# A change to a kernel

A Trainium2 kernel in Tile. Each change is traced through the code before it is run; then its result is given, and at the end why.

## The inputs

From the reference program:

~~~python
kernel_name = 'mk_adj_seq_d2_adj_512_4fa527'
~~~

The reference program's inputs, by name, type and shape:

~~~text
x: float32 [2708, 512]
adj: int32 [2708, 2708]
L0_gnn_Wq: float32 [512, 512]
L0_gnn_bq: float32 [512]
L0_gnn_Wk: float32 [512, 512]
L0_gnn_bk: float32 [512]
L0_gnn_Wv: float32 [512, 512]
L0_gnn_bv: float32 [512]
L0_gnn_Wo: float32 [512, 512]
L0_gnn_bo: float32 [512]
L0_gnn_W1: float32 [2048, 512]
L0_gnn_b1: float32 [2048]
L0_gnn_W2: float32 [512, 2048]
L0_gnn_b2: float32 [512]
L0_gnn_ln1_g: float32 [512]
L0_gnn_ln1_b: float32 [512]
L0_gnn_ln2_g: float32 [512]
L0_gnn_ln2_b: float32 [512]
L1_gnn_Wq: float32 [512, 512]
L1_gnn_bq: float32 [512]
L1_gnn_Wk: float32 [512, 512]
L1_gnn_bk: float32 [512]
L1_gnn_Wv: float32 [512, 512]
L1_gnn_bv: float32 [512]
L1_gnn_Wo: float32 [512, 512]
L1_gnn_bo: float32 [512]
L1_gnn_W1: float32 [2048, 512]
L1_gnn_b1: float32 [2048]
L1_gnn_W2: float32 [512, 2048]
L1_gnn_b2: float32 [512]
L1_gnn_ln1_g: float32 [512]
L1_gnn_ln1_b: float32 [512]
L1_gnn_ln2_g: float32 [512]
L1_gnn_ln2_b: float32 [512]
~~~

## The kernel

This version passes the check below. Parts that the changes do not touch are left out, as marked.

~~~python
from contextlib import ExitStack
import concourse.bass as bass
import concourse.tile as tile
from concourse import mybir
from concourse.masks import make_identity
from concourse._compat import with_exitstack
F32 = mybir.dt.float32
I32 = mybir.dt.int32
U16 = mybir.dt.uint16
BF16 = mybir.dt.bfloat16
AF = mybir.ActivationFunctionType
ALU = mybir.AluOpType
AX = mybir.AxisListType
PSUM = bass.MemoryType.PSUM
DRAM = bass.MemoryType.DRAM
P = 128
DM = 512
NH = 8
DK = DM // NH
FF = 2048
NC = DM // P
NP = NH // 2
NFC = FF // P
TB = 512
KB = 512
# ... lines 26 to 28 left out
SAFE = 60.0
LIST = 24
SEG = 247
Q4 = 32
CAPS = (22, 14, 13, 12, 12, 11, 11, 10, 10, 9, 9, 9, 9, 8, 8, 8, 7, 7, 7, 6, 5, 3)
SLOTS = 2
QB = 3
# ... lines 36 to 49 stand in the diff
    N = x.shape[0]
    NT = (N + P - 1) // P
    NKB = (N + KB - 1) // KB
    blocks = [(b, min(TB, N - b)) for b in range(0, N, TB)]
    const = ctx.enter_context(tc.tile_pool(name="const", bufs=1))
    big = ctx.enter_context(tc.tile_pool(name="big", bufs=1))
    dram = ctx.enter_context(tc.tile_pool(name="dram", bufs=1, space=DRAM))
# ... lines 57 to 64 left out
    def chunked(ap):
        return ap.rearrange("(c p) n -> p c n", p=P)
# ... lines 67 to 70 left out
    def project(w, srcT):
        kT = big.tile([P, NP, N], F32, tag="kT", name="kT")
        v = big.tile([P, NT, DM], F32, tag="v", name="v")
        with tc.tile_pool(name="pw", bufs=1) as pw, tc.tile_pool(
            name="px", bufs=3
        ) as px, tc.tile_pool(name="pp", bufs=4, space=PSUM) as pp:
            xs = {}
            def load(i):
                b, bw = blocks[i]
                xs[i] = px.tile([P, NC, TB], F32, tag="xg", name="xg")
                nc.sync.dma_start(out=xs[i][:, :, :bw], in_=chunked(srcT)[:, :, b : b + bw])
            load(0)
            wt = {}
            for n in ("Wk", "Wq", "Wv"):
                wt[n] = pw.tile([P, NC, DM], F32, tag=n, name=n)
                nc.sync.dma_start(out=wt[n], in_=chunked(w[n]))
            bk = pw.tile([P, NC], F32, name="bk")
            nc.sync.dma_start(out=bk, in_=w["bk"])
            bq = pw.tile([P, NC], F32, name="bq")
            nc.sync.dma_start(out=bq, in_=w["bq"])
            bv = spread(pw, w["bv"], "bv")
            for i, (b, bw) in enumerate(blocks):
                if i + 1 < len(blocks):
                    load(i + 1)
                xg = xs.pop(i)
                for m in range(NC):
                    ps = pp.tile([P, TB], F32, tag="ps", name="ps")
                    for c in range(NC):
                        nc.tensor.matmul(
                            ps[:, :bw],
# ... lines 101 to 105 left out
                    nc.scalar.activation(
                        kT[:, m, b : b + bw], ps[:, :bw], AF.Identity, bias=bk[:, m : m + 1]
                    )
                qs = px.tile([P, NC, TB], F32, tag="qs", name="qs", bufs=2)
                for m in range(NC):
                    ps = pp.tile([P, TB], F32, tag="ps", name="ps")
                    for c in range(NC):
                        nc.tensor.matmul(
                            ps[:, :bw],
                            wt["Wq"][:, c, m * P : (m + 1) * P],
# ... lines 116 to 119 left out
                    nc.vector.tensor_scalar(
                        qs[:, m, :bw], ps[:, :bw], bq[:, m : m + 1], DK**-0.5, ALU.add, ALU.mult
                    )
                nc.sync.dma_start(out=chunked(qT_d)[:, :, b : b + bw], in_=qs[:, :, :bw])
                for t0 in range(0, bw, P):
                    r = min(P, bw - t0)
                    ps = pp.tile([P, TB], F32, tag="ps", name="ps")
                    for c in range(NC):
                        nc.tensor.matmul(
                            ps[:r, :DM],
# ... lines 130 to 134 left out
                    nc.vector.tensor_tensor(v[:r, (b + t0) // P, :], ps[:r, :DM], bv[:r], ALU.add)
        return kT, v
    def attend(kT, v):
        with tc.tile_pool(name="aq", bufs=2) as aq, tc.tile_pool(
            name="am", bufs=2
        ) as am, tc.tile_pool(name="asc", bufs=4) as asc, tc.tile_pool(
            name="apt", bufs=6
        ) as apt, tc.tile_pool(name="asm", bufs=4) as asm, tc.tile_pool(
            name="ps_s", bufs=2, space=PSUM
        ) as ps_s, tc.tile_pool(name="ps_t", bufs=2, space=PSUM) as ps_t, tc.tile_pool(
            name="ps_c", bufs=2, space=PSUM
        ) as ps_c:
            ready = {}
            def prepare(t):
                q0, r = t * P, min(P, N - t * P)
                qt = aq.tile([P, NP, P], F32, tag="qt", name="qt")
                nc.sync.dma_start(out=qt[:, :, :r], in_=chunked(qT_d)[:, :, q0 : q0 + r])
                aj = am.tile([P, N], I32, tag="aj", name="aj", bufs=1)
                nc.sync.dma_start(out=aj[:r], in_=adj[q0 : q0 + r, :])
                mk = am.tile([P, N], F32, tag="mk", name="mk")
                nc.vector.tensor_scalar(mk[:r], aj[:r], 0.0, NEG, ALU.is_equal, ALU.mult)
# ... lines 156 to 161 left out
            def scores(t, j):
# ... lines 163 to 168 left out
                for c in range(NKB):
                    k0, kw = c * KB, min(KB, N - c * KB)
                    ps = ps_s.tile([P, 2, KB], F32, tag="ps", name="ps")
# ... lines 172 to 207 left out
            def weigh(t, j, s, rb, ct):
# ... lines 209 to 250 left out
                for g in range(0, NT, 4):
                    now = flip(g)
# ... lines 253 to 259 left out
            def finish(t, j, s, rb, ct):
                weigh(t, j, s, rb, ct)
                if j == NP - 1:
                    q0, r = t * P, min(P, N - t * P)
                    nc.sync.dma_start(out=chunked(cT_d)[:, :, q0 : q0 + r], in_=ct[:, :, :r])
# ... lines 265 to 276 left out
    def feed_forward(w, src, dst, dstT):
        w1 = big.tile([P, NC, FF], F32, tag="kT", name="w1")
        w2 = big.tile([P, NFC, DM], F32, tag="v", name="w2")
        with tc.tile_pool(name="fw", bufs=1) as fw, tc.tile_pool(
            name="fx", bufs=2
        ) as fx, tc.tile_pool(name="fh", bufs=NFC) as fh, tc.tile_pool(
            name="fs", bufs=4
        ) as fs, tc.tile_pool(name="ps_o", bufs=2, space=PSUM) as ps_o, tc.tile_pool(
            name="ps_t", bufs=2, space=PSUM
        ) as ps_t, tc.tile_pool(name="ps_f", bufs=3, space=PSUM) as ps_f:
            wo = fw.tile([P, NC, DM], F32, name="wo")
# ... lines 288 to 309 left out
            for f in range(0, NFC, 4):
                nc.sync.dma_start(
                    out=w2[:, f : f + 4, :], in_=chunked(w["W2"])[:, f : f + 4, :]
# ... lines 313 to 316 left out
            def norm(z, r, gain, shift):
# ... lines 318 to 325 left out
                nc.vector.tensor_scalar(
                    z[:r], z[:r], mv[:r, 0:1], rd[:r], ALU.subtract, ALU.mult
                )
                nc.vector.tensor_tensor(z[:r], z[:r], gain[:r], ALU.mult)
                nc.vector.tensor_tensor(z[:r], z[:r], shift[:r], ALU.add)
            def flip(z, r, to, t0):
# ... lines 332 to 334 left out
                nc.scalar.copy(to[:, :, t0 : t0 + r], tp[:, :, :r])
            def after_attention(i):
                b, bw = blocks[i]
                cg, xs = inputs.pop(i)
                hs = []
                for n, t0 in enumerate(range(0, bw, P)):
                    r = min(P, bw - t0)
                    ps = ps_o.tile([P, DM], F32, tag="po", name="po")
                    for c in range(NC):
                        nc.tensor.matmul(
                            ps[:r],
                            cg[:, c, t0 : t0 + r],
                            wo[:, c, :],
# ... lines 348 to 351 left out
                    nc.vector.tensor_tensor(h[:r], ps[:r], xs[n][:r], ALU.add)
                    norm(h, r, g1, e1)
                    hs.append(h)
                return hs
            def turn(i, hs):
                b, bw = blocks[i]
# ... lines 358 to 363 left out
            def hidden(i, hT):
                b, bw = blocks[i]
                fts = []
                for f in range(NFC):
                    ps = ps_f.tile([P, TB], F32, tag="pf", name="pf")
                    for c in range(NC):
                        nc.tensor.matmul(
                            ps[:, :bw],
                            w1[:, c, f * P : (f + 1) * P],
# ... lines 373 to 377 left out
                    nc.scalar.activation(ft[:, :bw], ps[:, :bw], AF.Relu, bias=b1[:, f : f + 1])
                    fts.append(ft)
                return fts
            def finish(i, hs, fts):
                b, bw = blocks[i]
                oT = None
                if dstT is not None:
                    oT = fx.tile([P, NC, TB], F32, tag="cg", name="oT")
                for n, t0 in enumerate(range(0, bw, P)):
                    r = min(P, bw - t0)
                    ps = ps_o.tile([P, DM], F32, tag="po", name="po")
                    for f in range(NFC):
                        nc.tensor.matmul(
                            ps[:r],
                            fts[f][:, t0 : t0 + r],
                            w2[:, f, :],
                            start=(f == 0),
                            stop=(f == NFC - 1),
                        )
                    z = fs.tile([P, DM], F32, tag="z", name="z", bufs=3)
                    nc.vector.tensor_tensor(z[:r], ps[:r], hs[n][:r], ALU.add)
                    norm(z, r, g2, e2)
                    nc.sync.dma_start(out=dst[b + t0 : b + t0 + r, :], in_=z[:r])
                    if oT is not None:
                        flip(z, r, oT, t0)
                if oT is not None:
                    nc.sync.dma_start(out=chunked(dstT)[:, :, b : b + bw], in_=oT[:, :, :bw])
            hs = after_attention(0)
            hT = turn(0, hs)
            for i in range(len(blocks)):
                more = i + 1 < len(blocks)
                if more:
# ... lines 410 to 412 left out
                if more:
                    hT = turn(i + 1, hs_next)
                finish(i, hs, fts)
                if more:
                    hs = hs_next
    for n, w in enumerate(layers):
        last = n == len(layers) - 1
        kT, v = project(w, xT if n == 0 else x1T_d)
# ... lines 421 to 427 stand in the diff
    LW = N - (NT - 1) * P
    NL = len(layers)
    assert len(CAPS) == NT and max(CAPS) < LIST
    by_hand = (
# ... lines 432 to 437 stand in the diff
    dram = ctx.enter_context(tc.tile_pool(name="dram", bufs=1, space=DRAM))
    wts = ctx.enter_context(tc.tile_pool(name="wts", bufs=1))
    rows = ctx.enter_context(tc.tile_pool(name="rows", bufs=1))
    small = ctx.enter_context(tc.tile_pool(name="small", bufs=4))
    dn = ctx.enter_context(tc.tile_pool(name="dn", bufs=2))
    ps_a = ctx.enter_context(tc.tile_pool(name="ps_a", bufs=1, space=PSUM))
    ps_f = ctx.enter_context(tc.tile_pool(name="ps_f", bufs=3, space=PSUM))
    ps = ctx.enter_context(tc.tile_pool(name="ps", bufs=3, space=PSUM))
    own = {}
    all_made = []
    at = None
    ident = const.tile([P, P], F32, name="ident")
    make_identity(nc, ident)
    ones = const.tile([P, P], F32, name="ones")
    nc.gpsimd.memset(ones, 1.0)
# ... lines 453 to 459 left out
    flags = const.tile([P, 4 + NL], F32, name="flags")
    nc.vector.memset(flags, 1.0)
    kv_d = [dram.tile([N, 2 * DM], F32, name=f"kv_d{n}") for n in range(NL)]
    q_d = [dram.tile([N, DM], F32, name=f"q_d{n}") for n in range(NL)]
    zT_d = [None] + [dram.tile([NT, P, NC, P], F32, name=f"zT_d{n}") for n in range(1, NL)]
    xb_d = [None] + [dram.tile([N, DM], F32, name=f"xb_d{n}") for n in range(1, NL)]
    rec_d = dram.tile([N, 2 * LIST], F32, name="rec_d")
    def chunked(ap):
        return ap.rearrange("(c p) n -> p c n", p=P)
# ... lines 469 to 480 stand in the diff
        nc.sync.dma_start(out=t, in_=w[name].to_broadcast([P, DM]))
        return t
    def given_column(w, name):
        t = small.tile([P, NC], F32, tag=name, name=name, bufs=1)
        nc.sync.dma_start(out=t, in_=w[name])
        return t
    def turned_row(col, name, scale):
        t = rows.tile([P, DM], F32, tag=name, name=name)
        dg = dn.tile([P, NC, P], F32, tag="row", name="dg", bufs=3)
        for c in range(NC):
            nc.vector.tensor_scalar(
                dg[:, c, :], ident, col[:, c : c + 1], scale, ALU.mult, ALU.mult
            )
        yield t
        pr = ps.tile([P, DM], F32, tag="g", name="pr")
        for c in range(NC):
            nc.tensor.matmul(pr[:, c * P : (c + 1) * P], ones, dg[:, c, :], start=True, stop=True)
        nc.vector.tensor_copy(t, pr)
    def project(xs, r, wm, name, other=False):
        o = (ps_f if other else ps).tile([P, DM], F32, tag="f" if other else "g", name=name)
# ... lines 501 to 511 left out
    def plus_rest(to, o, r, scale=None):
        for part in rest(o, r):
            if scale is None:
                nc.vector.tensor_tensor(to, part, to, ALU.add)
            else:
                nc.vector.scalar_tensor_tensor(to, part, scale, to, ALU.mult, ALU.add)
    def finish(steps):
        for _ in steps:
            pass
    def column(w, name):
        t = small.tile([P, NC], F32, tag=name, name=name, bufs=1)
# ... lines 523 to 526 left out
    def lists_of(pa):
# ... lines 528 to 566 left out
        by = pa.tile([P, LIST], F32, tag="by", name="by", bufs=1)
        nc.gpsimd.iota(
            by,
# ... lines 570 to 575 left out
        nc.gpsimd.affine_select(
            tri,
            ones,
# ... lines 579 to 585 left out
        def kept():
            t, tops = full.pop(0)
# ... lines 588 to 615 left out
        def counted():
# ... lines 617 to 654 left out
            while step < LIST:
                nxt = pa.tile([P, LIST], F32, tag=f"run{k}", name=f"run{k}", bufs=1)
# ... lines 657 to 673 left out
        def ranked(hot, before, half):
            at = pa.tile([P, NT], F32, tag="at", name="at", bufs=1)
            for h in range(2):
                ts = slice(h * half, (h + 1) * half)
                pr = ps_a.tile([P, DM], F32, tag=f"a{h}", name="pr")
# ... lines 679 to 686 left out
                nc.tensor.matmul(
                    pr[:, :w],
                    ones,
# ... lines 690 to 693 left out
                nc.vector.tensor_tensor(
                    hot[:, ts, :].rearrange("p t e -> p (t e)"),
                    hot[:, ts, :].rearrange("p t e -> p (t e)"),
                    pr[:, :w],
                    ALU.mult,
                )
                nc.vector.tensor_reduce(at[:, ts], hot[:, ts, :], AX.X, ALU.add)
# ... lines 701 to 712 left out
            for h in range(2):
# ... lines 714 to 726 left out
                nc.vector.tensor_scalar(who[:, :, 0, :], match, lane_no, None, ALU.mult)
                nc.vector.tensor_tensor(
# ... lines 729 to 731 left out
                    ALU.mult,
# ... lines 733 to 739 left out
                parts.append((one, who))
            return parts
        def inverted(parts):
            to = ps_a.tile([P, DM], F32, tag="a0", name="to")
            t = 0
            for one, who in parts:
                for i in range(NT // 2):
                    r = size(t)
                    nc.tensor.matmul(
                        to[:, : 2 * NT],
# ... lines 750 to 755 left out
            sums = pa.tile([P, 2 * NT], F32, tag="sums", name="sums", bufs=1)
            nc.vector.tensor_copy(sums, to[:, : 2 * NT])
            nc.vector.tensor_tensor(ident_i, sums[:, :NT], sums[:, NT:], ALU.add)
        return lists, counted, (ranked, inverted)
    def first(w, meanwhile):
        xg = []
        def load():
# ... lines 763 to 765 left out
            t = wts.tile([P, NC, XB], F32, tag=f"w1_{5 + i % 3}", name="xg")
            xg.append(t)
            step = bw if i else P
            for a in range(0, bw, step):
                nc.sync.dma_start(
                    out=t[:, :, a : a + step], in_=chunked(xT)[:, :, b + a : b + a + step]
                )
                yield
        def tokens(t, again):
            i, c0 = t * P // XB, t * P % XB
            if c0 == 0 and len(xg) < 2 * XBS:
                finish(load())
            xs = xg[i + again * XBS]
            return lambda c: xs[:, c, c0 : c0 + size(t)]
        wk = wts.tile([P, NC, DM], F32, tag="wk", name="wk")
        halves = load()
        next(halves)
        for c in range(NC):
            nc.sync.dma_start(out=wk[:, c, :], in_=chunked(w["Wk"])[:, c, :])
            if c == 0:
                cols = [given_column(w, "bk")]
        cols.append(given_column(w, "bq"))
        finish(halves)
        turning = turned_row(cols[0], "bk", 1.0)
        bk = next(turning)
        wv = matrix(w, "Wv", "wv")
# ... lines 792 to 802 stand in the diff
            kv = wts.tile([P, 2 * DM], F32, tag=f"w2_{5 + t % 3}", name="kvs")
            k = project(xs, r, wk, "k")
            if t == 0:
                finish(turning)
            if t < NT - 1:
                nc.vector.tensor_tensor(kv[:r, :DM], k[:r], bk[:r], ALU.add)
            v = project(xs, r, wv, "v", other=True)
            nc.scalar.copy(kv[:r, DM:], v[:r])
            if before:
                nc.scalar.dma_start(**before)
            before = dict(out=kv_d[0][t * P : t * P + r, :], in_=kv[:r])
            if t == 0:
                finish(load())
            while done < min(NT, 1 + LEAD * t):
                lists(done)
# ... lines 818 to 830 stand in the diff
            plus_rest(kv[:r, DM:], v, r)
            nc.scalar.dma_start(**before)
        return bq, wq, counts, placing, pa, tokens, last_keys
    def first_queries(bq, wq, counts, placing, pa, tokens, last_keys, meanwhile):
        nonlocal at
        ranked, inverted = placing
        made = []
        def evicted(t, q, qs):
            r = size(t)
            nc.vector.scalar_tensor_tensor(
                qs[:r, t % 2], q[:r], DK**-0.5, bq[:r], ALU.mult, ALU.add
            )
            plus_rest(qs[:r, t % 2], q, r, DK**-0.5)
        def written():
            t, qs = made.pop(0)
# ... lines 846 to 850 left out
                r = size(t + i)
                nc.sync.dma_start(out=q_d[0][(t + i) * P : (t + i) * P + r, :], in_=qs[:r, i])
        for t in range(NT):
            r = size(t)
            q = project(tokens(t, 1), r, wq, "q", other=t % 2 > 0)
            if t % 2 == 0 and made:
                written()
# ... lines 858 to 874 stand in the diff
                made.append((t, qs))
            if t == 0:
                held = q
            else:
                evicted(t, q, qs)
            if t in LISTS:
                i = 2 + 2 * LISTS.index(t)
                for g in order[i : i + 2]:
                    list_of(g)
            if t == OWN:
                zTs = [turned_own(g, xr) for g, xr in zip(order, xrs)]
# ... lines 886 to 891 stand in the diff
        all_made.append(True)
    def list_of(g):
        gather(listed[: size(g), g, :], rec_d, ident_i[: size(g), g : g + 1])
    def own_rows(g):
        r = size(g)
        xr = dn.tile([P, DM], F32, tag="row", name="xr", bufs=3)
        gather(xr[:r], x, ident_i[:r, g : g + 1])
        return xr
    def turned_own(g, xr):
        zT = dn.tile([P, NC, P], F32, tag="cT", name="zT", bufs=3)
        flip(xr, size(g), zT[:, :, : size(g)])
        return zT
    def own_query(g, zT, to, bq, wq):
        r = size(g)
        q = project(lambda c: zT[:, c, :r], r, wq, "q")
        nc.vector.scalar_tensor_tensor(to[:r], q[:r], DK**-0.5, bq[:r], ALU.mult, ALU.add)
        plus_rest(to[:r], q, r, DK**-0.5)
# ... lines 909 to 920 left out
    def checked():
        sc = at.tile([P, LIST, NH], F32, tag="sc", name="checks", bufs=2)
        sc = sc.rearrange("p s h -> p (s h)")
        longer, most, least = sc[:, :NT], sc[:, NT : NT + 1], sc[:, NT + 1 : NT + 3]
        nc.vector.memset(least, 0.0)
        for g in range(NT):
            nc.gpsimd.tensor_copy(longer[:, g : g + 1], minus[:, g, CAPS[g] : CAPS[g] + 1])
        nc.vector.tensor_reduce(most, longer, AX.X, ALU.max)
        nc.vector.tensor_scalar(flags[:, 1:2], most, 0.0, None, ALU.is_lt)
        nc.vector.tensor_reduce(least[:, 0:1], minus[:, : NT - 1, 0], AX.X, ALU.min)
        nc.vector.tensor_copy(least[:LW, 1:2], minus[:LW, NT - 1, 0:1])
        nc.vector.tensor_scalar(flags[:, 2:4], least, 0.0, None, ALU.is_equal)
    def fetch(n, to, table, g):
        r = size(g)
        if n == 0:
            gather(to[:r], table, ident_i[:r, g : g + 1])
        else:
            nc.sync.dma_start(out=to[:r], in_=table[g * P : g * P + r, :])
    def gather(to, table, s):
        return nc.gpsimd.indirect_dma_start(
            out=to,
# ... lines 942 to 947 left out
    def asked(n, g):
        r = size(g)
        if g in own:
            return own.pop(g)
# ... lines 952 to 961 left out
    class Tile:
# ... lines 963 to 967 left out
        def weights(self, kv, s0, c):
            r = self.r
            nc.vector.tensor_tensor(
# ... lines 971 to 973 left out
                ALU.mult,
            )
            nc.vector.tensor_reduce(
                self.sc[:r, s0 : s0 + c, :],
                kv[:r, :c, :DM].rearrange("p s (h d) -> p s h d", d=DK),
                AX.X,
                ALU.add,
            )
        def weigh(self, kv, s0, c):
# ... lines 983 to 990 left out
            to = self.acc[:r] if s0 == 0 else kv[:r, :, DM:]
            for i in range(1, c):
                for h in range(NH):
                    hd = slice(h * DK, (h + 1) * DK)
                    nc.scalar.activation(
                        to[:, i, hd],
# ... lines 997 to 1000 left out
            nc.vector.tensor_tensor(
                to[:, 0, :].rearrange("p (h d) -> p h d", d=DK),
                kv[:r, 0, DM:].rearrange("p (h d) -> p h d", d=DK),
                p[:r, s0, :].unsqueeze(2).to_broadcast([r, NH, DK]),
                ALU.mult,
# ... lines 1006 to 1010 left out
        def sums(self, peak):
            r, g, S, acc, wide = self.r, self.g, CAPS[self.g], self.acc, self.wide
            while wide > 1:
# ... lines 1014 to 1018 left out
            nc.vector.tensor_reduce(
                peak[:r, g : g + 1],
                self.sc[:r, :S, :].rearrange("p s h -> p (s h)"),
                AX.X,
# ... lines 1023 to 1025 left out
            su = small.tile([P, NH], F32, tag="su", name="su")
            nc.vector.tensor_reduce(
                su[:r], self.p[:r, :S, :].rearrange("p s h -> p h s"), AX.X, ALU.add
# ... lines 1029 to 1031 left out
        def divided(self):
            r = self.r
            cx = at.tile([P, DM], F32, tag="cx", name="cx", bufs=CXB)
# ... lines 1035 to 1041 left out
    written = [[] for _ in range(NL)]
    def rows_of_keys(n):
        if n == NL - 1 and not places:
            places.extend([None] * KVB + ["wk", "wv"])
        elif n < NL - 1 and all_made and not places:
            places.extend([None] * KVB + ["wq"])
        tag = places[0] if places else None
        if places:
            places.append(places.pop(0))
        if tag is None:
            return at.tile([P, SLOTS, 2 * DM], F32, tag="kv", name="kv", bufs=KVB)
        kv = wts.tile([P, NC, DM], F32, tag=tag, name="kv")
        return kv.rearrange("p c n -> p (c n)").rearrange("p (s n) -> p s n", s=SLOTS)
    def loads(n):
        ready = []
        for g, s0, c in (chunk for g in order for chunk in chunks_of(g)):
            r = size(g)
            kv = rows_of_keys(n)
            for s in range(s0, s0 + c):
                load = gather(kv[:r, s - s0, :], kv_d[n], idx[:r, g, s : s + 1])
                for move in written[n]:
                    tc.add_manual_dep(
# ... lines 1064 to 1068 left out
                        reason="every row of keys is in its place",
                    )
                written[n].clear()
            ready.append(kv)
            if len(ready) > EARLY:
                yield ready.pop(0)
        yield from ready
    def norm(z, r, gain, shift):
        st = small.tile([P, 6], F32, tag="st", name="st")
        nc.vector.bn_stats(st[:r], z[:r])
        mv = small.tile([P, 2], F32, tag="mv", name="mv")
        nc.vector.bn_aggr(mv[:r], st[:r])
        va = small.tile([P, 1], F32, tag="va", name="va")
        nc.vector.tensor_scalar(va[:r], mv[:r, 1:2], EPS, None, ALU.add)
        rd = small.tile([P, 1], F32, tag="rd", name="rd")
        nc.gpsimd.tensor_tensor(rd[:r], va[:r], mhalf[:r], ALU.pow)
        nc.vector.scalar_tensor_tensor(
            z[:r], z[:r], mv[:r, 0:1], gain[:r], ALU.subtract, ALU.mult
        )
        nc.vector.scalar_tensor_tensor(z[:r], z[:r], rd[:r], shift[:r], ALU.mult, ALU.add)
    def flip(z, r, to, shift=None):
        tp = ps.tile([P, NC, P], F32, tag="g", name="tp")
        for c in range(NC):
            nc.tensor.transpose(tp[:, c, :r], z[:r, c * P : (c + 1) * P], ident[:r, :r])
        if shift is None:
            nc.scalar.copy(to, tp[:, :, :r])
            return
        for c in range(NC):
            nc.scalar.activation(
                to[:, c, :], tp[:, c, :r], AF.Identity, bias=shift[:, c : c + 1]
            )
    class Layer:
        def __init__(self, n, w):
# ... lines 1102 to 1114 stand in the diff
            t = wts.tile([P, NC, 2 * P], F32, tag=f"w1_{j}", name="w1")
            by.dma_start(
                out=t, in_=chunked(self.w["W1"])[:, :, 2 * P * j : 2 * P * (j + 1)]
            )
            self.w1.append(t)
        def load_w2(self, j, by=nc.sync):
# ... lines 1121 to 1135 stand in the diff
                return
            self.g2 = row(w, "ln2_g")
            if self.n == NL - 1:
                self.e2 = row(w, "ln2_b", "e2")
            else:
                self.e2 = sum_of("ln2_b", "e2", layers[self.n + 1]["bo"])
        def load_next(self):
# ... lines 1143 to 1149 stand in the diff
                both = at.tile([P, SLOTS, DM], F32, tag="acc", name="zTs", bufs=2)
                places += [both[:, i] for i in range(SLOTS)]
            places += [at.tile([P, DM], F32, tag="cx", name="zTs", bufs=CXB) for _ in range(CXB)]
            places.append(temp())
            places = [place.rearrange("p (c t) -> p c t", c=NC) for place in places]
            for g, place in zip(tiles, places):
                nc.sync.dma_start(out=place, in_=zT_d[self.n][g])
            return list(zip(tiles, places))
        def queries(self, tiles):
            zTs = []
            for i in range(len(tiles) + 1):
                while len(zTs) < min(i + 3, len(tiles)):
                    zT = dn.tile([P, NC, P], F32, tag="cT", name="zT", bufs=3)
                    nc.sync.dma_start(out=zT, in_=zT_d[self.n][tiles[len(zTs)]])
                    zTs.append(zT)
                yield
                if i < len(tiles):
                    self.query(tiles[i], zTs[i])
            self.kept()
            yield
        def query(self, g, zT):
            r = size(g)
            q = project(lambda c: zT[:, c, :r], r, self.wq, "q")
            qs = dn.tile([P, DM], F32, tag="row", name="qs", bufs=3)
            nc.vector.scalar_tensor_tensor(
                qs[:r], q[:r], DK**-0.5, self.bq[:r], ALU.mult, ALU.add
            )
            plus_rest(qs[:r], q, r, DK**-0.5)
            self.kept()
            self.due = (g, qs)
# ... lines 1180 to 1185 left out
        def attended(self, block, got):
            cTs, hs = [], []
            for g in block:
                r = size(g)
                cx = got.pop(g)
                cT = dn.tile([P, NC, P], F32, tag="cT", name="cT", bufs=3)
                flip(cx, r, cT[:, :, :r], self.bv)
                xb = dn.tile([P, DM], F32, tag="row", name="xb", bufs=3)
                fetch(self.n, xb, x if self.n == 0 else xb_d[self.n], g)
                cTs.append((g, r, cT, xb))
            yield
            for g, r, cT, xb in cTs:
                o = project(lambda c: cT[:, c, :r], r, self.wo, "o")
                h = dn.tile([P, DM], F32, tag="h", name="h", bufs=4)
                nc.vector.tensor_tensor(h[:r], o[:r], xb[:r], ALU.add)
                plus_rest(h[:r], o, r)
                if self.n == 0:
                    nc.vector.tensor_tensor(h[:r], h[:r], self.bo[:r], ALU.add)
                norm(h, r, self.g1, self.e1b2)
                hs.append(h)
                yield
            yield hs
        def turned(self, block, hs):
            hT = dn.tile([P, NC, 2 * P], F32, tag="hT", name="hT", bufs=1)
            c0 = 0
            for g, h in zip(block, hs):
                r = size(g)
                flip(h, r, hT[:, :, c0 : c0 + r], self.nb2)
                c0 += r
            return hT
        def feed_forward(self, block, hs, hT):
# ... lines 1217 to 1219 left out
            apart = self.n == NL - 1 and block == blocks[-1]
            if apart:
                wide = [
                    at.tile([P, SLOTS, 2 * DM], F32, tag="kv", name="fts", bufs=KVB)
                    for _ in range(2)
                ]
                wide = [t.rearrange("p s (i w) -> p (s i) w", w=2 * P) for t in wide]
            def second(f, only=None):
                c0 = 0
                for g, a in zip(block, accs):
# ... lines 1230 to 1233 left out
                    nc.tensor.matmul(
                        a[:r],
                        fts[f][:, c0 : c0 + r],
                        self.w2[f // 2][:, f % 2, :],
# ... lines 1238 to 1241 left out
            def quarters(f):
                c0 = 0
                for g, a in zip(block, accs):
                    r = size(g)
                    for i in range(f - 3, f + 1) if r <= Q4 else ():
                        q = i % 4 * Q4
                        nc.tensor.matmul(
                            a[q : q + r],
                            fts[i][:, c0 : c0 + r],
                            self.w2[i // 2][:, i % 2, :],
# ... lines 1252 to 1255 left out
            for f in range(NFC):
# ... lines 1257 to 1270 left out
                fts.append(ft)
# ... lines 1272 to 1284 left out
            for g, a, h in zip(block, accs, hs):
# ... lines 1286 to 1295 left out
                zs.append(z)
            yield zs
        def keys_values(self, block, zs):
            n = self.n + 1
            kvs = at.tile([P, SLOTS, 2 * DM], F32, tag="kv", name="kvs", bufs=KVB)
            zTs = []
            for g, z in zip(block, zs):
                r = size(g)
                zT = dn.tile([P, NC, P], F32, tag="cT", name="zT", bufs=3)
                if r < P:
                    nc.gpsimd.memset(zT, 0.0)
                flip(z, r, zT[:, :, :r], self.nbo)
                zTs.append(zT)
            yield
            for i, (g, z, zT) in enumerate(zip(block, zs, zTs)):
# ... lines 1311 to 1321 left out
            for i, g in enumerate(block):
                r = size(g)
                written[n].append(
# ... lines 1325 to 1327 left out
    now = Layer(0, layers[0])
    blocks = [(20, 19), (18, 17), (7, 9), (6, 10), (5, 11), (0, 16)]
    blocks += [(1, 15), (2, 14), (3, 13), (4, 12), (NT - 1, 8)]
    NB = len(blocks)
    order = [g for block in blocks for g in block]
    def attend(n, got):
        peak = small.tile([P, NT], F32, tag="peak", name="peak", bufs=1)
# ... lines 1335 to 1337 left out
        for g in order:
            cuts = chunks_of(g)
            steps += [(g, s0, c, i, i + 1 == len(cuts)) for i, (_, s0, c) in enumerate(cuts)]
            if g == order[1]:
                steps += [None] * 3
        steps += [None] * 3
        kv = next(loaded)
        yield 0.0
        q = asked(n, order[0])
        done = [None] * 3
        for k, step in enumerate(steps):
            if step:
                g, s0, c, i, last = step
                if i == 0:
                    while q is None:
                        q = asked(n, g)
                        if q is None:
                            yield None
                    t, q = Tile(g, q), None
                if k > 0:
                    kv = next(loaded)
                t.weights(kv, s0, c)
                if i > 0 and q is None and g != order[-1]:
                    q = asked(n, order[order.index(g) + 1])
                done.append((t, kv, s0, c, last))
            else:
                done.append(None)
            t3, t2, t1 = done[-4:-1]
            if t1:
                t1[0].weigh(*t1[1:4])
            if t2 and t2[-1]:
                t2[0].sums(peak)
            if t3 and t3[-1]:
                got[t3[0].g] = t3[0].divided()
            yield c / SLOTS if step else 0.2
        nc.vector.tensor_reduce(flags[:, 4 + n : 5 + n], peak, AX.X, ALU.max)
# ... lines 1374 to 1384 stand in the diff
            credit -= cost
    def through(k):
        while blocks[k][-1] not in got:
# ... lines 1388 to 1408 stand in the diff
            through(0)
            early[0] = now.attended(blocks[0], got)
            next(early[0])
        if t == NT - 5:
            for _ in blocks[0]:
# ... lines 1414 to 1424 stand in the diff
        nxt = None if last else Layer(n + 1, layers[n + 1])
        if n > 0:
# ... lines 1427 to 1449 stand in the diff
        turning = projecting = None
        for k, block in enumerate(blocks):
            more = k + 1 < NB
            asking = iter(())
            if n > 0 and k + AHEAD < NB:
                asking = now.queries(blocks[k + AHEAD])
# ... lines 1456 to 1476 stand in the diff
                    finish(asking)
                    hT = now.turned(blocks[k + 1], hs_next)
                if k == 0 and len(now.w1) < NFC // 2 and f % 2 == 0:
                    now.load_w1(len(now.w1), nc.scalar)
# ... lines 1481 to 1486 stand in the diff
                    if (k, f) == (0, 12):
# ... lines 1488 to 1495 stand in the diff
                        i, name, scale = (1, "bk", 1.0) if k == 1 else (0, "bq", DK**-0.5)
                        turning = turned_row(now.cols[i], name, scale)
                        rows_of = now if k == 1 else nxt
                        setattr(rows_of, name, next(turning))
                    if f == 3 and k in (1, 3):
                        finish(turning)
                if not last and not more:
                    if f % 2:
                        nxt.load_w1(f // 2)
                        if f > 2:
                            nxt.load_w2(f // 2 - 1)
# ... lines 1507 to 1524 stand in the diff
            nxt.kept()
            for g in order[:2]:
                own[g] = asked(n + 1, g)
# ... lines 1528 to 1546 stand in the diff
_COLUMNS = ("bq", "bk", "b1")
_ROWS = ("bv", "bo", "b2", "ln1_g", "ln1_b", "ln2_g", "ln2_b")
def kernel(**inputs):
    import numpy as _np
    import concourse.bacc as _bacc
    import concourse.tile as _tile
    from concourse import mybir as _mybir
    from concourse.bass_utils import run_bass_kernel_spmd as _run
# ... lines 1555 to 1562 left out
    adj = given("in_adj", _np.asarray(inputs["adj"]))
    layers = []
    for n in range(2):
        w = {}
        for k in _MATRICES:
            w[k] = given(f"in_{n}_{k}", _np.asarray(inputs[f"L{n}_gnn_{k}"]).T)
        for k in _COLUMNS:
            w[k] = given(f"in_{n}_{k}", _np.asarray(inputs[f"L{n}_gnn_{k}"]).reshape(-1, 128).T)
        for k in _ROWS:
            w[k] = given(f"in_{n}_{k}", _np.asarray(inputs[f"L{n}_gnn_{k}"]).reshape(1, -1))
        layers.append(w)
    out = nc.dram_tensor("out_0", x.shape, _mybir.dt.float32, kind="ExternalOutput").ap()
    with _tile.TileContext(nc) as tc:
        gnn_transformer(tc, xa, xTa, adj, layers, out)
    r = _run(nc, [arrays], core_ids=[0])
    return r.results[0]["out_0"]
~~~

## The check

Each version is built for the chip and then run in the instruction-level simulator with its race detector on. The run must end, and the outputs must be finite and agree with the reference within bounds. A version can fail by a data race, a semaphore race, a deadlock, NaN or inf, wrong values, a read of memory that it has not written, or a refusal by the build. The simulator fills memory that was never written with NaN and refuses most reads of bytes that still belong to an earlier tile. Tile gives a tile its slot at its first write; tiles of one tag take their slots in the order in which the code first writes them, while other ready work may be reordered; a deadlock over slots is found when the kernel is built.

## Change 1, to the kernel above

~~~diff
--- before.py
+++ after.py
@@ -36,14 +36,14 @@
 LAG = 3
 KVB = 5
 CXB = 3
-AHEAD = 8
+AHEAD = 10
 XB, XBS = 256, 11
 LEAD = 1.3
 QT = 6
-OWN = 6
-LISTS = (6, 9, 11, 17, 18, 19)
+OWN = 7
+LISTS = (6, 9, 11, 14, 15, 17, 18, 19, 20, 21)
 EARLY = 3
-PACE = (0.62, 0.72)
+PACE = ((0.45, 0.8, 0.55), (0.5, 0.8, 0.7))
 @with_exitstack
 def by_rows(ctx: ExitStack, tc: tile.TileContext, x, xT, adj, layers, out):
     nc = tc.nc
@@ -421,7 +421,7 @@
         attend(kT, v)
         feed_forward(w, x if n == 0 else x1_d, out if last else x1_d, None if last else x1T_d)
 @with_exitstack
-def by_edges(ctx: ExitStack, tc: tile.TileContext, x, xT, adj, layers, out, good):
+def by_edges(ctx: ExitStack, tc: tile.TileContext, x, xT, adj, layers, out, redo):
     nc = tc.nc
     N = x.shape[0]
     NT = (N + P - 1) // P
@@ -432,6 +432,8 @@
         mybir.EngineType.PE,
         mybir.EngineType.Activation,
         mybir.EngineType.SP,
+        mybir.EngineType.DVE,
+        mybir.EngineType.Pool,
     )
     ctx.enter_context(tc.manual_schedule(engines=set(by_hand)))
     const = ctx.enter_context(tc.tile_pool(name="const", bufs=1))
@@ -469,12 +471,12 @@
     def matrix(w, name, tag, by=None):
         src = chunked(w[name])
         t = wts.tile([P, src.shape[1], src.shape[2]], F32, tag=tag, name=tag)
-        if by:
+        if by is nc.scalar:
             by.dma_start(out=t, in_=src)
             return t
         k = max(1, src.shape[1] // 4)
         for c in range(0, src.shape[1], k):
-            nc.sync.dma_start(out=t[:, c : c + k, :], in_=src[:, c : c + k, :])
+            (by or nc.sync).dma_start(out=t[:, c : c + k, :], in_=src[:, c : c + k, :])
         return t
     def row(w, name, tag=None):
         t = rows.tile([P, DM], F32, tag=tag or name, name=name)
@@ -792,11 +794,8 @@
         pa = tc.tile_pool(name="pa", bufs=2)
         lists, counted, placing = lists_of(pa.__enter__())
         done, before = 0, None
-        in_turn = ExitStack()
         for t in range(NT):
             r = size(t)
-            if t == NT - 2:
-                in_turn.enter_context(tc.manual_schedule(engines={mybir.EngineType.DVE}))
             if t == NT - 1:
                 counts = counted()
             xs = tokens(t, 0)
@@ -818,13 +817,10 @@
                 done += 1
             meanwhile(t)
             if t == QT:
-                wq = wts.tile([P, NC, DM], F32, tag="wq", name="wq")
-                for c in range(NC):
-                    nc.gpsimd.dma_start(out=wq[:, c, :], in_=chunked(w["Wq"])[:, c, :])
+                wq = matrix(w, "Wq", "wq", nc.gpsimd)
                 turning = turned_row(cols[1], "bq", DK**-0.5)
                 bq = next(turning)
                 finish(turning)
-        in_turn.close()
         def last_keys():
             nc.vector.tensor_tensor(kv[:r, :DM], k[:r], bk[:r], ALU.add)
             plus_rest(kv[:r, :DM], k, r)
@@ -858,17 +854,17 @@
             if t == 1:
                 parts = ranked(*counts)
                 evicted(0, held, qs)
-                last_keys()
             if t == 3:
                 inverted(parts)
+                last_keys()
                 pa.__exit__(None, None, None)
                 at = ctx.enter_context(tc.tile_pool(name="at", bufs=2))
-                for g in blocks[0]:
+                for g in order[:3]:
                     own[g] = at.tile([P, DM], F32, tag="q", name="q", bufs=QB)
                 to = dict(own)
                 for g in order[:2]:
                     list_of(g)
-                xrs = [own_rows(g) for g in blocks[0]]
+                xrs = [own_rows(g) for g in order[:3]]
                 next(ahead)
             if t % 2 == 0:
                 qs = wts.tile([P, 2, DM], F32, tag=f"w2_{5 + (t // 2 + 1) % 3}", name="qs")
@@ -886,6 +882,8 @@
                 for g, zT in zip(blocks[0], zTs):
                     own_query(g, zT, to[g], bq, wq)
                     advance(0.5)
+            if t == OWN + 5:
+                own_query(order[2], zTs[2], to[order[2]], bq, wq)
             meanwhile(t)
         while made:
             written()
@@ -1102,13 +1100,13 @@
             self.n, self.w, self.w1, self.w2, self.due = n, w, [], [], None
         def load_first(self):
             w = self.w
-            self.wo = matrix(w, "Wo", "wo")
+            self.wo = matrix(w, "Wo", "wo", nc.gpsimd if self.n == 0 else None)
             self.bv = column(w, "bv")
             if self.n == 0:
                 self.bo = row(w, "bo")
             self.g1 = row(w, "ln1_g")
             self.nb2 = column(w, "b2")
-            nc.vector.tensor_scalar(self.nb2, self.nb2, -1.0, None, ALU.mult)
+            self.unsettled = [self.nb2]
             self.b1 = small.tile([P, NFC], F32, tag="b1", name="b1", bufs=2)
             nc.sync.dma_start(out=self.b1, in_=w["b1"])
         def load_w1(self, j, by=nc.sync):
@@ -1121,15 +1119,19 @@
             t = wts.tile([P, 2, DM], F32, tag=f"w2_{j}", name="w2")
             by.dma_start(out=t, in_=chunked(self.w["W2"])[:, 2 * j : 2 * j + 2, :])
             self.w2.append(t)
-        def load_second(self, part, temp, later=None):
+        def settle(self):
+            for t in self.unsettled:
+                if isinstance(t, tuple):
+                    nc.vector.tensor_tensor(t[0], t[0], t[1], ALU.add)
+                else:
+                    nc.vector.tensor_scalar(t, t, -1.0, None, ALU.mult)
+            self.unsettled = []
+        def load_second(self, part, temp):
             w = self.w
             def sum_of(one, tag, other):
                 t, u = row(w, one, tag), temp()
                 nc.sync.dma_start(out=u, in_=other.to_broadcast([P, DM]))
-                if later is None:
-                    nc.vector.tensor_tensor(t, t, u, ALU.add)
-                else:
-                    later.append((t, u))
+                self.unsettled.append((t, u))
                 return t
             if not part:
                 self.e1b2 = sum_of("ln1_b", "e1b2", w["b2"])
@@ -1143,7 +1145,7 @@
             nxt = layers[self.n + 1]
             self.cols = given_column(nxt, "bq"), given_column(nxt, "bk")
             self.nbo = column(nxt, "bo")
-            nc.vector.tensor_scalar(self.nbo, self.nbo, -1.0, None, ALU.mult)
+            self.unsettled.append(self.nbo)
         def preloaded(self, tiles, temp):
             places = []
             for _ in range(2):
@@ -1374,11 +1376,18 @@
         nc.vector.tensor_scalar(
             flags[:, 4 + n : 5 + n], flags[:, 4 + n : 5 + n], SAFE, None, ALU.is_le
         )
+    def settled():
+        held = small.tile([P, 1], F32, tag="held", name="held", bufs=1)
+        nc.vector.tensor_reduce(held, flags, AX.X, ALU.min)
+        pr = ps.tile([P, DM], F32, tag="g", name="pr")
+        nc.tensor.matmul(pr[:1, :1], ones[:, :1], held, start=True, stop=True)
+        nc.vector.tensor_scalar(redo, pr[:1, :1], P - 0.5, None, ALU.is_lt)
+        return nc.values_load(redo[0:1, 0:1], min_val=0, max_val=1)
     credit = 0.0
     def advance(more):
         nonlocal credit
         credit = min(credit + more, 1.5)
-        while credit > 0 and len(got) < CXB - 1:
+        while credit > 0 and len(got) < CXB:
             cost = next(ahead, None)
             if cost is None:
                 break
@@ -1388,21 +1397,22 @@
             next(ahead)
     got = {}
     ahead = attend(0, got)
-    early, sums = {}, []
+    early = {}
     def beside_keys(t):
         if t == NT - 5:
             now.load_first()
         if t > NT - 3:
-            now.load_second(t + 2 - NT, temp, sums)
-            now.load_w1(t + 2 - NT)
-            now.load_w2(t + 2 - NT)
+            now.load_second(t + 2 - NT, temp)
+            now.load_w1(t + 2 - NT, nc.gpsimd)
+            now.load_w2(t + 2 - NT, nc.gpsimd)
     def beside_queries(t):
-        if t == 3:
-            for total, other in sums:
-                nc.vector.tensor_tensor(total, total, other, ALU.add)
-        if t > 4 and t % 2 and len(now.w2) < 5:
-            now.load_w1(len(now.w1), nc.scalar)
-            now.load_w2(len(now.w2), nc.scalar)
+        if t < 2:
+            now.load_w1(t + 2, nc.gpsimd)
+            now.load_w2(t + 2, nc.gpsimd)
+        if t == 6:
+            now.settle()
+            now.load_w1(4, nc.scalar)
+            now.load_w2(4, nc.scalar)
         if t > OWN:
             advance(0.65)
         if t == NT - 6:
@@ -1414,11 +1424,7 @@
                 next(early[0])
     def temp():
         return dn.tile([P, DM], F32, tag="h", name="temp", bufs=4)
-    in_order, in_turn = ExitStack(), ExitStack()
-    in_order.enter_context(tc.manual_schedule(engines={mybir.EngineType.Pool}))
-    made = first(layers[0], beside_keys)
-    in_turn.enter_context(tc.manual_schedule(engines={mybir.EngineType.DVE}))
-    first_queries(*made, beside_queries)
+    first_queries(*first(layers[0], beside_keys), beside_queries)
     behind, pool = None, []
     for n in range(NL):
         last = n == NL - 1
@@ -1427,23 +1433,22 @@
             streamed = now.queries(order[8 : 2 * AHEAD])
             got = {}
             ahead = attend(n, got)
-            with tc.manual_schedule(engines={mybir.EngineType.DVE}):
-                for _ in range(2):
-                    now.query(*pool.pop(0))
-                next(ahead)
+            for _ in range(2):
+                now.query(*pool.pop(0))
+            next(ahead)
+            next(streamed)
+            while pool:
+                advance(0.55)
+                now.query(*pool.pop(0))
+            for i in range(2 * AHEAD - 12):
+                advance(0.55)
                 next(streamed)
-                while pool:
-                    advance(0.4)
-                    now.query(*pool.pop(0))
-                for i in range(2 * AHEAD - 10):
-                    advance(0.4)
-                    next(streamed)
-                through(0)
-                early[n] = now.attended(blocks[0], got)
+            through(0)
+            early[n] = now.attended(blocks[0], got)
+            next(early[n])
+            for _ in blocks[0]:
                 next(early[n])
-                for _ in blocks[0]:
-                    next(early[n])
-                finish(streamed)
+            finish(streamed)
             now.load_w2(NFC // 2 - 1)
         *_, hs = early[n]
         hT = now.turned(blocks[0], hs)
@@ -1456,21 +1461,16 @@
             for f, zs in enumerate(now.feed_forward(block, hs, hT)):
                 if f == NFC:
                     break
-                if f == 14:
-                    in_turn.close()
-                if k + n == 0:
-                    for g in order[14 + f : 15 + f]:
-                        list_of(g)
                 if f in (5, 6, 7, 8) and behind:
                     next(behind)
-                if more and f == 10 + (k + n == 0):
+                if more and f == 10 + 2 * (k + n == 0):
                     through(k + 1)
                     projecting = now.attended(blocks[k + 1], got)
                     next(projecting)
-                if more and f == 11 + (k + n == 0):
+                if more and f == 11 + 2 * (k + n == 0):
                     for hs_next in projecting:
                         advance(0.5 if k else 0.0)
-                advance(PACE[n] if k else 0.8 if f < 11 else 0.4)
+                advance(PACE[n][(f > 2) + (f > 10)] if k else 0.8 if f < 11 else 0.4)
                 if f in (0, 3, 7, 9):
                     next(asking, None)
                 if more and f == NFC - 1:
@@ -1481,6 +1481,12 @@
                     now.load_w2(len(now.w2), nc.scalar)
                 if n > 0 and (k, f) == (0, 2):
                     now.load_second(1, temp)
+                if last and not more and f == 8:
+                    checked()
+                if last and not more and f == 14:
+                    again = settled()
+                if not more and f == 0:
+                    finish(ahead)
                 if not last:
                     if (k, f) == (0, 15):
                         now.load_next()
@@ -1488,8 +1494,9 @@
                         now.kv = [matrix(nxt.w, "Wk", "wk", nc.scalar)]
                     if (k, f) == (0, 13):
                         now.kv.append(matrix(nxt.w, "Wv", "wv", nc.scalar))
+                    if (k, f) == (1, 0):
+                        now.settle()
                     if (k, f) == (NB - 1, 0):
-                        finish(ahead)
                         places.clear()
                         now.wq = matrix(nxt.w, "Wq", "wq")
                     if f == 1 and k in (1, 3):
@@ -1507,18 +1514,16 @@
                     if f == 6:
                         nxt.load_first()
                         nxt.load_second(0, temp)
+                    if f == 13:
+                        nxt.settle()
                     if f == 7:
                         finish(ahead)
                         pool += nxt.preloaded(order[:8], temp)
-            in_order.close()
             if not last:
                 behind = now.keys_values(block, zs)
             if more:
                 hs = hs_next
-        finish(ahead)
-        if last:
-            checked()
-        else:
+        if not last:
             nxt.wq = now.wq
             for _ in range(2):
                 nxt.query(*pool.pop(0))
@@ -1528,19 +1533,12 @@
             finish(behind)
             behind = None
             now = nxt
-    held = small.tile([P, 1], F32, tag="held", name="held", bufs=1)
-    nc.vector.tensor_reduce(held, flags, AX.X, ALU.min)
-    pr = ps.tile([P, DM], F32, tag="g", name="pr")
-    nc.tensor.matmul(pr[:1, :1], ones[:, :1], held, start=True, stop=True)
-    nc.vector.tensor_copy(good, pr[:1, :1])
+    return again
 def gnn_transformer(tc: tile.TileContext, x, xT, adj, layers, out):
     nc = tc.nc
     with tc.tile_pool(name="result", bufs=1) as result:
-        good = result.tile([1, 1], F32, name="good")
-        by_edges(tc, x, xT, adj, layers, out, good)
         redo = result.tile([1, 1], I32, name="redo")
-        nc.vector.tensor_scalar(redo, good, P - 0.5, None, ALU.is_lt)
-        again = nc.values_load(redo[0:1, 0:1], min_val=0, max_val=1)
+        again = by_edges(tc, x, xT, adj, layers, out, redo)
         with tc.If(again > 0):
             by_rows(tc, x, xT, adj, layers, out)
 _MATRICES = ("Wq", "Wk", "Wv", "Wo", "W1", "W2")
~~~

### Trace

1. Hunks in order.
- Constants: AHEAD 8→10, OWN 6→7, LISTS has 10 entries ending in 21, PACE becomes a 2×3 table.
- `by_edges` takes `redo` (I32 [1,1]); DVE and Pool join `by_hand` for the whole function; the `in_turn`/`in_order` scopes go.
- `matrix`: a non-scalar `by` issues chunked DMAs; `wq` is loaded through it on gpsimd.
- `first_queries`: `last_keys()` moves from t=1 to t=3; `own` and `xrs` cover `order[:3]` (tag `q`, bufs QB=3; tag `row`, bufs 3); third `own_query` at t=12.
- `load_first`, `load_second`, `load_next`: negations and sums deferred to `settle()`; temps use tag `h`, bufs 4.
- `settled()` new; `advance` allows `len(got) < CXB`.
- `beside_keys`/`beside_queries`: w1/w2 0..3 on gpsimd, 4 on scalar at t=6, `settle()` at t=6.
- Layer-1 entry: new loop counts. Main loop: `list_of` removed; `through` at f=12/13 for the first block; `checked`, `settled`, `finish(ahead)` and two `settle` calls move inside.

2. NT = len(CAPS) = 22; `order` = 20,19,18,17,7,9,6,10,…,21,8. Are all lists gathered? t=3 covers `order[:2]`; LISTS index j covers `order[2+2j : 4+2j]`, j=0..9, so 2..21. All 22 are emitted by t=21, which replaces the removed `order[14+f]` gathers.

3. Does attention read a list before it is gathered? `loads` runs EARLY=3 chunks of 2 slots ahead. Tile 20 has 3 chunks, tile 19 has 3; `next(ahead)` at t=3 pulls 4 chunks, tiles 20 and 19 only. Further advances begin at t=8 (`t > OWN`) and at t=7 by 1.0; lists 18, 17 exist from t=6. Total credit to t=21 is about 1+14×0.65 ≈ 10 chunks plus `through(0)`. Tiles 20,19,18,17 take 3+3+4+4=14 chunks; with 3 ahead the loader reaches tiles 7 and 9 at most, listed at t=9. The lists stay ahead of the loader.

4. Is `zTs[2]` defined? At t=7 `zip(order, xrs)` gives three `zT` tiles of tag `cT`, bufs 3. Two are released by `own_query` at t=7, the third at t=12. `attended(blocks[0])` at t=16 takes two `cT` slots, after all three are free. `xrs` fill three `row` slots at t=3 and are read at t=7; `dg` for bq (tag `row`) is finished in `first` at t=QT. No other printed `row` write falls in t=3..7.

5. Is `own[18]` read before it is written? `asked` pops `own[18]` as soon as tile 19 reaches chunk i=1, which is only a Python reference. The read is `t.weights` of tile 18. Steps: 20×3 (costs 1,1,0.5 for CAPS 5), 19×3 (1,1,1), three `None` (0.2), then 18. Credit, cost subtracted after each step:
- t=7: +0.5, step0 → −0.5; +0.5 → 0, nothing.
- t=8: 0.65, step1 → −0.35. t=9: 0.3, step2 → −0.2. t=10: 0.45, step3 → −0.55. t=11: 0.1, step4 → −0.9.
- t=12: `own_query(order[2], …)` precedes `meanwhile(t)`; credit −0.25.
- t=13: step5.

Tile 18 is first read at t≥14, after the write at t=12. With `q` bufs 3: tiles 20, 19, 18 hold the slots, 18 takes its slot at t=12, and tile 17 is first asked during tile 18, once tile 20's products are issued.

6. Deferred sums. `beside_keys` t=17 `load_first` sets `unsettled=[nb2]`; t=20, 21 append e1b2 and e2 with two `h` temps; `settle()` at t=6 of the queries precedes their first uses at t=17, in `turned` and in `feed_forward`. `load_next` at (0,15) appends `nbo`, settled at (1,0). `nbo` is read in `keys_values`, a generator created after block 0 and first stepped at (1,5). For `nxt`: load at f=6, settle at f=13 of the last block; its `h` temp is held with `hs` (2) and the preloaded temp (1): 4 of 4. `zs` allocation is left out. Had `zs` tag `h`, it is written at f=16, after the settle frees one slot and the preloaded temp still holds one; the earlier code had the same three others live at that point. Layer 1 part 1 (`NL-1`) loads `e2` by `row`, with nothing deferred.

7. `e1b2` for `nxt` reuses a bufs=1 `rows` tag; the last block's `norm` with the old one ran in block 9, so the slot is free at f=6. `nb2` of layer 0 was last read by `turned` at (9,15).

8. Weight slots on the in-order Pool queue. Tags `w1_0..3`, `w2_0..3` are fresh; `xg` uses `w1_5..7`, `kvs`/`qs` use `w2_5..7`. These DMAs wait for no slot. All are F32→F32, legal on SWDGE. `wo` is fresh too. `len(w1)`=5 at the main loop, as before.

9. `last_keys` at t=3: it holds PSUM `k` (tag `g`, 3 bufs) and `v` (tag `f`, 3 bufs) of t=21. `q` at t=0 and t=2 take `g`: k, q0, q2 = 3 live at most, q0 freed at t=1; `f`: v, q1, q3 = 3. The `kv` of t=21 has tag `w2_5` (21%3=0). `qs` at t=0 is `w2_6`, t=2 `w2_7`, t=4 `w2_5`, first written at t=4, after `last_keys` at t=3. The store of `kv_d[0]` is emitted before `next(ahead)` in the same t=3, so the gathers follow it.

10. Layer-1 queries: 8 preloaded, `streamed` = `order[8:20]`, 12 tiles; `asking` only at k=0, `blocks[10]` = `order[20:22]`. All 22 are covered. `streamed` has 14 yields; 1 + 8 `next` calls fit, and `finish` drains the rest. It holds three `cT` tiles in flight while `attended` takes two more. After 9 calls, queries 0..7 are done and zT 0..10 are loaded (i=8: min(11,12)); zT 8, 9, 10 are unread. Is this new? Before: 8 tiles, 1+6=7 calls, i=6, all 8 loaded, queries 0..5 done, so zT 6, 7 live: two slots, one free.

11. Following that: before, `attended` needed two `cT` with one free slot, while zT 6, 7 were read only in `finish(streamed)`. The first `cT` is freed by `project` of `o`, but `flip` of the second `cT` writes on ACT; PE order is transposes 0, transposes 1, `o`0, `o`1, so `o`0 frees the slot and the second copy proceeds. One slot sufficed. Now zT 8, 9, 10 hold all three slots. The ACT write `flip(cx, r, cT…)` needs a slot; a slot frees only when `query(tiles[8])` matmuls run in `finish(streamed)`. On hand-ordered PE these follow the `o` matmuls, which read `cT`. Recount: call 1 stops at i=0 with 3 loaded; call m stops at i=m−1 with min(m+2,12) loaded and m−1 queried; m=9 gives 11 loaded, 8 queried. Three live: the cycle is closed.

12. Remaining places. `settled()`: `checked` at f=8 and the peak flag from `finish(ahead)` at f=0 precede it; an I32 output from `is_lt` was used before, now from PSUM, which DVE may read. `len(got) < CXB` lets `got` reach 3 of 3 `cx` slots, no fourth through `advance`.

13. Weighing: the `cT` slot cycle at the layer-1 entry (zT 8–10 wait on PE queries placed behind `o`, which waits on a `cT` slot) follows from printed lines on every schedule. The forecast is a deadlock found at build.

Verdict before the run: it deadlocks (chance of passing: 6 in 100).

### Result

The version deadlocked.

~~~text
DeadlockException: Deadlock detected!
Tile cT_7966 (needed by I-7972, InstActivation from kernel.py::1095) is waiting for a slot of tag 'cT' (without tag= or offset=, a tile's tag is its name) of pool 'dn' (bufs=3); all of that tag's slots are held by zT_7921, zT_7931, zT_7964.
If the tiles on a line above must be live at the same time, raise bufs= for their tag or give some of them another tag.
  line 1573, in kernel: with _tile.TileContext(nc) as tc:
~~~

## Trying a fix

Steps 10 and 11 found this fault: `zT_7921`, `zT_7931` and `zT_7964` are the unread tiles 8, 9 and 10 of `streamed`, and `I-7972` is the copy in `flip` for `attended`. `range(2 * AHEAD - 12)` set it off. The repair is to leave a `cT` slot free before `attended`.

~~~diff
--- before.py
+++ after.py
@@ -1441,5 +1441,5 @@
                 advance(0.55)
                 now.query(*pool.pop(0))
-            for i in range(2 * AHEAD - 12):
+            for i in range(2 * AHEAD - 10):
                 advance(0.55)
                 next(streamed)
~~~

Eleven calls stop at i=10: all 12 tiles are loaded, 0 to 9 are queried, and two `cT` slots are held. The first `cT` takes the third; its `o` product frees it for the second, as in the passing kernel. The two more `advance(0.55)` calls bring the credit to 7.7, which reaches into tile 18, whose query is done. The new hand order of DVE and Pool later in layer 1 could still hide a second fault. Chance of passing: 77 in 100.

The patched version passed the check.

The run confirms that two more steps of `streamed` clear the cycle, which is one found when the kernel is built. The patch cures the fault and keeps the change; two more queries precede `through(0)`. Loading with `i + 2` in `queries` is another place, not run. The forecast's "bring the credit to 7.7" is false: `min(credit + more, 1.5)` caps it, and 7.7 is the sum of 14 additions.

## Why change 1 failed

The rule fits the message and the code: a slot returns only after its tile's last access, here its last reader. Before the change, six passes of the loop left two unread tiles of an 8-tile stream, so one slot stayed free. That one served both context tiles in turn, because the first `o` product needs only the first of them. PE ordered by hand cannot bring the later queries forward.

On a chip. The build stops while the instructions are being ordered, so no program exists and nothing reaches a chip.

The trace in hindsight. Steps 10 and 11 decided it, and they hold: the count of three live tiles against two before is what the run bore out, and step 11's "One slot sufficed" is what the patched version rests on.

Step 3 is rough in "Total credit to t=21 is about 1+14×0.65 ≈ 10 chunks": `steps` holds three `None` entries after tile 19's chunks, each costing 0.2, and tile 20's last chunk costs 0.5, so credit does not equal chunks. Steps 3 and 5 inferred chunk sizes from the left-out `chunks_of`, and step 6 left the tag of `zs` open. The patched version leaves the lines of steps 2 to 9 alone and passes the check.

To carry over. When a loop count or prefetch range changes around a generator that loads tiles ahead, count the tiles of that tag still unread where the generator pauses. If they fill `bufs` and the next writer of the tag feeds instructions that a hand-ordered engine runs before their readers, the slots form a cycle.
